# A change to a kernel

A Trainium2 kernel in raw Bass. Each change is traced through the code before it is run; then its result is given, and at the end why.

## The inputs

From the reference program:

~~~python
kernel_name = 'mk_lm_tower_d2_tok_ids256_r4_5f1791'
~~~

The reference program's inputs, by name, type and shape:

~~~text
x: int32 [128, 128]
fside_BS_outcomes: float32 [128, 128]
fside_BS_timestamps: float32 [128, 128]
L0_tok_h_q: float32 [25000, 64]
L0_tok_W_o: float32 [1]
L0_tok_W_dt: float32 [1]
L0_tok_W_proj_w: float32 [64, 66]
L0_tok_W_proj_b: float32 [64]
L0_tok_ln_g: float32 [64]
L0_tok_ln_b: float32 [64]
L0_attn_E: float32 [64, 256]
L0_attn_Dx: float32 [256, 64]
L0_attn_Dy: float32 [256, 64]
L0_ffn_gamma: float32 [64]
L0_ffn_beta: float32 [64]
L0_ffn_Wr: float32 [64, 8]
L0_ffn_br: float32 [8]
L0_ffn_W1: float32 [8, 64, 128]
L0_ffn_b1: float32 [8, 128]
L0_ffn_W2: float32 [8, 128, 64]
L0_ffn_b2: float32 [8, 64]
L1_attn_Wq: float32 [64, 64]
L1_attn_bq: float32 [64]
L1_attn_Wk: float32 [64, 64]
L1_attn_bk: float32 [64]
L1_attn_Wv: float32 [64, 64]
L1_attn_bv: float32 [64]
L1_attn_Wo: float32 [64, 64]
L1_attn_bo: float32 [64]
L1_ffn_Wg: float32 [64, 8]
L1_ffn_bg: float32 [8]
L1_ffn_W1: float32 [8, 64, 256]
L1_ffn_b1: float32 [8, 256]
L1_ffn_W2: float32 [8, 256, 64]
L1_ffn_b2: float32 [8, 64]
~~~

## The kernel

This version passes the check below. Parts that the changes do not touch are left out, as marked.

~~~python
from contextlib import ExitStack
import concourse.bass as bass
from concourse import mybir
ALU = mybir.AluOpType
ACT = mybir.ActivationFunctionType
AX = mybir.AxisListType
F32 = mybir.dt.float32
F32R = mybir.dt.float32r
I32 = mybir.dt.int32
U32 = mybir.dt.uint32
P = 128
G = 4
D = 64
N = 256
NCH = N // P
NE = 8
GT = G * P
EPS = 1e-5
DECAY = 0.97
TINY = 1e-12
LAYERS = 2
class Order:
    def __init__(self, eng, sem):
        self.eng, self.sem, self.n = eng, sem, 0
    def one(self):
        self.n += 1
        return 1
    def restart(self):
        if self.n:
            self.eng.wait_ge(self.sem, self.n)
            self.eng.sem_clear(self.sem)
            self.n = 0
class Weights:
    pass
def tower(nc, a, out):
    B = a["x"].shape[0]
    NG = B // G
    TOK = B * P
    NQ = a["L0_tok_h_q"].shape[0]
    H1 = a["L1_ffn_W1"].shape[2]
    ctx = ExitStack()
    with ctx:
        def sb(name, shape, dt=F32):
            return ctx.enter_context(nc.sbuf_tensor(name, shape, dt))
        def ps(name, shape):
            return ctx.enter_context(nc.psum_tensor(name, shape, F32))
        def sem(name):
            return ctx.enter_context(nc.semaphore(name))
        w = Weights()
        w.h_all = sb("h_all", [P, B, D])
        w.gates = [nc.dram_tensor(f"gates{layer}", (NE, TOK), F32).ap() for layer in range(2)]
# ... lines 52 to 56 left out
        w.wproj = sb("wproj", [D + 3, D])
# ... lines 58 to 61 left out
        w.sel_in = sb("sel_in", [P, G, G])
        w.sel_out = sb("sel_out", [G, G, P])
# ... lines 64 to 89 left out
def _setup(nc, a, w, B, NQ, stage):
    def sb(name, shape, dt=F32):
        return stage.enter_context(nc.sbuf_tensor(name, shape, dt))
    def sem(name):
        return stage.enter_context(nc.semaphore(name))
    bank = [stage.enter_context(nc.psum_tensor(f"st_bank{i}", [P, 512], F32)) for i in range(7)]
# ... lines 96 to 119 left out
    def row(ap, n):
        return ap.rearrange("(o d) -> o d", o=1).broadcast_to([n, ap.shape[0]])
    def col(ap):
        return ap.rearrange("(d o) -> d o", o=1)
# ... lines 124 to 153 left out
        rows = slice(half * D, half * D + D)
# ... lines 155 to 165 left out
    ALL = 16 * len(loads)
    with nc.Block() as block:
        @block.sync
        def _(sp):
            with nc.allow_non_contiguous_dma(reason="small weights, once"):
                for dst, src in loads[0::2]:
                    sp.dma_start(dst, src).then_inc(loaded, 16)
        @block.gpsimd
        def _(pool):
            own = Order(pool, g_order)
            nc.gpsimd.memset(w.ident[:], 1.0).then_inc(g_order, own.one())
            nc.gpsimd.memset(w.sel_in[:], 1.0).then_inc(g_order, own.one())
            nc.gpsimd.memset(w.sel_out[:], 1.0).then_inc(g_order, own.one())
            nc.gpsimd.memset(w.mhalf[:], -0.5).then_inc(g_order, own.one())
            nc.gpsimd.memset(w.eps[:], EPS).then_inc(g_order, own.one())
            nc.gpsimd.iota(w.iota_e[:], pattern=[[1, NE]], base=0, channel_multiplier=0,
                           allow_small_or_imprecise_dtypes=True).then_inc(g_order, own.one())
            nc.gpsimd.iota(lnmask[:], pattern=[[1, P]], base=-1, channel_multiplier=-1,
                           allow_small_or_imprecise_dtypes=True).then_inc(g_order, own.one())
            nc.gpsimd.memset(slot[:], DECAY).then_inc(g_order, own.one())
            pool.wait_ge(g_order, own.n)
            nc.gpsimd.affine_select(out=w.ident[:], in_=w.ident[:], compare_op=ALU.is_equal, fill=0.0,
# ... lines 188 to 190 left out
            nc.gpsimd.affine_select(out=w.sel_out[:], in_=w.sel_out[:], compare_op=ALU.is_equal,
                                    fill=0.0, base=0, pattern=[[-1, G], [0, P]], channel_multiplier=1).then_inc(g_order, own.one())
            nc.gpsimd.tensor_scalar(w_full[:], lnmask[:], 0.0, None, ALU.max).then_inc(g_order, own.one())
            pool.wait_ge(g_order, own.n)
            nc.gpsimd.tensor_tensor(slot[:], slot[:], w_full[:], ALU.pow).then_inc(g_order, own.one())
# ... lines 196 to 220 left out
        def _(act):
            with nc.allow_non_contiguous_dma(reason="small weights, once"):
                for dst, src in loads[1::2]:
                    act.dma_start(dst, src).then_inc(loaded, 16)
            act.wait_ge(moved, 1)
            own = Order(act, a_order)
            nc.scalar.activation(logt[:], bank[6][:, 2 * P:3 * P], ACT.Abs).then_inc(a_order, own.one())
            act.wait_ge(a_order, own.n)
            nc.scalar.activation(w.feat_all[:, :, 1], logt[:], ACT.Ln, bias=1.0).then_inc(a_order, own.one())
            act.wait_ge(a_order, own.n)
            nc.scalar.activation(logt[:, 0:1], logt[:, 0:1], ACT.Copy).then_inc(made, 1)
        @block.vector
        def _(dve):
# ... lines 234 to 237 left out
            nc.vector.tensor_copy(natural[:, 0, :], idx_raw[:]).then_inc(built, 1)
            nc.vector.tensor_scalar(w.f0_wr[:], wr0[:], gamma[:, 0:1], None, ALU.mult).then_inc(order, own.one())
            nc.vector.tensor_copy(w.f1_w1_hi[:], w1b[:]).then_inc(order, own.one())
            dve.wait_ge(order, own.n)
            nc.vector.tensor_tensor(w.f1_w1_lo[:], w1b[:], w.f1_w1_hi[:].bitcast(F32), ALU.subtract).then_inc(order, own.one())
            dve.wait_ge(moved, 1)
            nc.vector.tensor_scalar(w.idx_all[:], bank[0][:, 0:P], 0.0, float(NQ - 1), ALU.max, ALU.min).then_inc(order, own.one())
            nc.vector.tensor_copy(w.feat_all[:, :, 0], bank[0][:, P:2 * P]).then_inc(order, own.one())
            for src, hi, lo in ((bank[1][:, 0:N], w.dx_hi, w.dx_lo), (bank[1][:, N:2 * N], w.dy_hi, w.dy_lo),
# ... lines 247 to 249 left out
                nc.vector.tensor_tensor(lo[:], src, hi[:].bitcast(F32), ALU.subtract).then_inc(order, own.one())
            nc.vector.tensor_copy(w.et[:], bank[2][:, 0:P].rearrange("p (c d) -> p c d", c=NCH)).then_inc(order, own.one())
            nc.vector.tensor_copy(w.wproj[0:D + 2, :], bank[2][0:D + 2, P:P + D]).then_inc(order, own.one())
            nc.vector.tensor_copy(w.wv2[:, D:D + 1], bank[3][:, 0:1]).then_inc(order, own.one())
            nc.vector.tensor_copy(w.wv2[:, D + 1:D + 2], bank[3][:, D:D + 1]).then_inc(order, own.one())
# ... lines 255 to 260 left out
            nc.vector.tensor_tensor(w.f0_br[:], bank[4][:, NE:2 * NE], w.f0_br[:], ALU.add).then_inc(order, own.one())
            nc.vector.tensor_scalar(w1a[:], w1a[:], gamma[:, 0:1], None, ALU.mult).then_inc(order, own.one())
            dve.wait_ge(order, own.n)
            nc.vector.tensor_copy(w.f0_w1_hi[:], w1a[:]).then_inc(order, own.one())
# ... lines 265 to 275 left out
            dve.wait_ge(order, own.n)
            nc.vector.tensor_scalar(w.feat_all[:], w.feat_all[:], -5.0, 5.0, ALU.max, ALU.min).then_inc(order, own.one())
            dve.wait_ge(order, own.n)
K = 8
def turns(eng, steps, NG, own):
    lanes = -(-steps // K)
    first = lanes - 1 + (lanes - 1) % 2
    def iteration(it, odd):
        for slot in range(K):
            for lane in reversed(range(lanes)):
                g = it - lane
                if lane * K + slot < steps and not (isinstance(g, int) and not 0 <= g < NG):
                    yield lane * K + slot, g, (odd + lane) % 2
        own.restart()
    for it in range(first):
        yield from iteration(it, it % 2)
    with eng.Fori(first // 2, NG // 2) as pair:
        for u in range(2):
            yield from iteration(pair * 2 + u, u)
    for it in range(NG, NG + lanes - 1):
        yield from iteration(it, it % 2)
def some(count):
    return not (isinstance(count, int) and count <= 0)
def held(eng, value):
    return value if isinstance(value, int) else eng.snap(value)
def parity_count(g, q, each):
    return each * (g // 2 + 1) if isinstance(g, int) else g * (each // 2) + (each - q * (each // 2))
def wide(ap, n):
    return ap.unsqueeze(2).to_broadcast([ap.shape[0], ap.shape[1], n])
def rows(ap, n):
    return ap.unsqueeze(1).to_broadcast([ap.shape[0], n, ap.shape[1]])
(GATHER, T1, PROJ, Z1, STATS2, E2, T2, U,
 S, R, GRAM, A, Z3, T3, Y, V,
 H1, STATS5, V5, Z5, T4, GATE, W, WB,
 _F24, _F25, _F26, F0, F1, F2, F3, F4,
 SUM, _L33, TF) = range(35)
def _layer0(nc, a, w, NG, stage, out):
    def sb(name, shape, dt=F32):
        return stage.enter_context(nc.sbuf_tensor(name, shape, dt))
    def ps(name, shape):
        return stage.enter_context(nc.psum_tensor(name, shape, F32))
    def sem(name):
        return stage.enter_context(nc.semaphore(name))
    xin = [sb(f"xin{q}", [P, G, D + 4]) for q in range(2)]
    idx_g = sb("idx_g", [P, 2, G], I32)
    xt = sb("xt", [D + 3, GT])
    st = {k: sb(f"st{k}", [P, G, 2]) for k in range(1, 6)}
    bn = {k: sb(f"bn{k}", [P, G, 6]) for k in range(1, 6)}
    ve = {k: sb(f"ve{k}", [P, G]) for k in range(1, 6)}
    rs = {k: sb(f"rs{k}", [P, G]) for k in range(1, 6)}
    nb = {k: sb(f"nb{k}", [P, G]) for k in range(1, 6)}
    z = {k: sb(f"z{k}", [P, G, D]) for k in range(1, 6)}
    vn = {k: sb(f"vn{k}", [P, G]) for k in (2, 5)}
    rn = {k: sb(f"rn{k}", [P, G]) for k in (2, 5)}
    rr5 = sb("rr5", [P, G])
    zg = sb("zg", [P, G, D])
    h0 = [sb(f"h0_{q}", [P, G, D]) for q in range(2)]
    h1 = sb("h1", [P, G, D])
    lnv = sb("lnv", [P, G, D])
    split = {k: sb(f"split{k}", [P, G, 2 * D], F32R) for k in (2, 3, 5)}
    et_in = sb("et_in", [P, GT], F32R)
    at_in = sb("at_in", [P, GT], F32R)
    xs = [sb(f"xs{q}", [P, GT], F32R) for q in range(2)]
    u = sb("u", [P, NCH, GT])
    usum = sb("usum", [P, GT])
    m_c, sig, r_c, s_c = (sb(n, [G, P]) for n in ("m_c", "sig", "r_c", "s_c"))
    ab = sb("ab", [P, GT])
    d_in = sb("d_in", [P, NCH, GT])
    x = sb("x", [P, NCH, GT])
    pm = sb("pm", [P, GT])
    y = sb("y", [P, NCH, GT])
    logits, top = sb("logits", [P, G, NE]), sb("top", [P, G, NE])
    ix, ixf = sb("ix", [P, G, NE], U32), sb("ixf", [P, G, 2])
    gap, th, wt2 = sb("gap", [P, G]), sb("th", [P, G]), sb("wt2", [P, G, 2])
    eq = sb("eq", [P, 2, G, NE])
    gate = sb("gate", [P, G, NE])
    gt = sb("gt", [G * NE, P])
    wb = [sb(f"wb{q}", [P, NE // 2, GT]) for q in range(2)]
# ... lines 354 to 356 left out
    p_t, p_tm, p_gr = ps("p_t", [P, 512]), ps("p_tm", [P, 2 * G, D]), ps("p_gr", [P, 512])
    p_u, p_h, p_y = ps("p_u", [P, NCH, GT]), ps("p_h", [P, 2, GT]), ps("p_y", [P, GT])
# ... lines 359 to 364 left out
    z_ready = {k: sem(f"z_ready{k}") for k in range(1, 6)}
# ... lines 366 to 370 left out
    in_ready = {k: sem(f"in_ready{k}") for k in (2, 3, 5)}
    u_psum, u_ready, usum_ready = sem("u_psum"), sem("u_ready"), sem("usum_ready")
    s_ready, r_ready, r_psum, ab_ready = sem("s_ready"), sem("r_ready"), sem("r_psum"), sem("ab_ready")
# ... lines 374 to 380 left out
    d_own, a_own, p_own, t_own, s_own = sem("d_own"), sem("a_own"), sem("p_own"), sem("t_own"), sem("s_own")
    ones_ready = sem("ones_ready")
    stored = sem("stored")
    NPAIR = NE // 2
    def ahead(g, n):
        return min(g + n, NG) if isinstance(g, int) else g + n
    def seqs(g):
        return w.h_all[:, bass.ds(g * G, G), :]
    with nc.Block() as block:
        @block.gpsimd
        def _(pool):
# ... lines 392 to 395 left out
            def power(k, src):
                nc.gpsimd.tensor_tensor(ve[k][:], src, w.eps[:], ALU.add).then_inc(p_own, own.one())
                pool.wait_ge(p_own, own.n)
            for step, g, q in turns(pool, TF + 1, NG, own):
# ... lines 400 to 411 left out
                if step in (PROJ, STATS2, A, V, STATS5):
                    k = {PROJ: 1, STATS2: 2, A: 3, V: 4, STATS5: 5}[step]
                    pool.wait_ge(stats[k], g + 1)
                    power(k, st[k][:, :, 1])
                    nc.gpsimd.tensor_tensor(rs[k][:], ve[k][:], w.mhalf[:], ALU.pow).then_inc(rstd[k], 1)
                if step == Z1:
                    pool.wait_ge(z_ready[1], g + 1)
                    nc.gpsimd.tensor_tensor(zg[:], z[1][:], rows(w.lng[:], G), ALU.mult).then_inc(p_own, own.one())
                    pool.wait_ge(p_own, own.n)
                    nc.gpsimd.tensor_tensor(h0[q][:], zg[:], rows(w.lnb[:], G), ALU.add).then_inc(h0_ready, 1)
                if step in (E2, V5):
                    k = {E2: 2, V5: 5}[step]
# ... lines 424 to 426 left out
                if step == T2:
                    pool.wait_ge(z_ready[2], g + 1)
                    pool.wait_ge(rn_ready[2], g + 1)
                    nc.gpsimd.tensor_tensor(lnv[:], z[2][:], wide(rn[2][:], D), ALU.mult).then_inc(lnv_ready, 1)
                if step == U:
                    pool.wait_ge(u_ready, g + 1)
                    nc.gpsimd.tensor_tensor(usum[:], u[:, 0, :], u[:, 1, :], ALU.add).then_inc(usum_ready, 1)
                if step in (F2, F3, F4, SUM):
                    p = {F2: 1, F3: 2, F4: 3, SUM: 4}[step] - 1
# ... lines 436 to 443 left out
        def _(pe):
            own = Order(pe, t_own)
            def transposes(src, width):
                for j in range(G):
                    last = nc.tensor.transpose(p_t[0:width, j * P:(j + 1) * P], src(j), w.ident[:])
                return last
            def stacked(dst, hi, lo, moving):
                nc.tensor.matmul(dst, hi, moving, start=True, stop=False)
                return nc.tensor.matmul(dst, lo, moving, start=False, stop=True)
            def down(g, p):
                pe.wait_ge(hid_ready, g * NE + (2 * p + 2))
                if some(g * NPAIR + p):
                    pe.wait_ge(part_ready, g * NPAIR + p)
                for half in range(2):
                    last = nc.tensor.matmul(p_y[half * D:half * D + D, :], w.f0_w2[:, 2 * p + half, 0, :],
                                            hid[:, p % 2, half, :], start=True, stop=True)
                last.then_inc(down_psum, 1)
            pe.wait_ge(ones_ready, 1)
            for step, g, q in turns(pe, TF + 1, NG, own):
                if step == T1:
                    pe.wait_ge(gathered[q], parity_count(g, q, 16 * G))
                    pe.wait_ge(feat_ready, g + 1)
                    transposes(lambda j: xin[q][:, j, 0:D + 3], D + 3).then_inc(t1_ready, 1)
                if step == PROJ:
                    pe.wait_ge(xt_ready, g + 1)
                    for j in range(G):
                        last = nc.tensor.matmul(p_tm[:, j, :], xt[:, j * P:(j + 1) * P], w.wproj[:],
                                                start=True, stop=True)
                    last.then_inc(proj_ready, 1)
                if step in (T2, T3, T4):
                    k = {T2: 2, T3: 3, T4: 5}[step]
                    pe.wait_ge(split_ready[k], g + 1)
                    transposes(lambda j: split[k][:, j, :].bitcast(F32), P).then_inc(t_ready[k], 1)
                if step == U:
                    pe.wait_ge(in_ready[2], g + 1)
                    for c in range(NCH):
                        cols = slice(c * P, (c + 1) * P)
                        last = stacked(p_u[:, c, :], w.dx_hi[:, cols], w.dx_lo[:, cols], et_in[:])
                    last.then_inc(u_psum, 1)
                if step == S:
                    pe.wait_ge(usum_ready, g + 1)
                    for j in range(G):
                        last = nc.tensor.matmul(p_gr[0:G, 0:P], w.sel_in[:, j, :], usum[:, j * P:(j + 1) * P],
                                                start=(j == 0), stop=(j == G - 1))
                    last.then_inc(s_ready, 1)
                if step == R:
                    pe.wait_ge(r_ready, g + 1)
                    for j in range(G):
                        last = nc.tensor.matmul(p_gr[:, j * P:(j + 1) * P], w.sel_out[:, j, :], r_c[:],
                                                start=True, stop=True)
                    last.then_inc(r_psum, 1)
                if step == GRAM:
                    pe.wait_ge(x_ready, g + 1)
                    for j in range(G):
                        tile = slice(j * P, (j + 1) * P)
                        for c in range(NCH):
                            last = nc.tensor.matmul(p_gr[:, tile], x[:, c, tile], x[:, c, tile],
                                                    start=(c == 0), stop=(c == NCH - 1))
                    last.then_inc(gram_ready, 1)
                if step == A:
                    pe.wait_ge(pm_ready, g + 1)
                    pe.wait_ge(lnv_ready, g + 1)
                    for j in range(G):
                        last = nc.tensor.matmul(p_gr[:, j * D:(j + 1) * D], pm[:, j * P:(j + 1) * P], lnv[:, j, :],
                                                start=True, stop=True)
                    last.then_inc(a_ready, 1)
                if step == Y:
                    pe.wait_ge(in_ready[3], g + 1)
                    for c in range(NCH):
                        cols = slice(c * P, (c + 1) * P)
                        last = stacked(p_u[:, c, :], w.dy_hi[:, cols], w.dy_lo[:, cols], at_in[:])
                    last.then_inc(y_psum, 1)
                if step == V:
                    pe.wait_ge(y_ready, g + 1)
                    for j in range(G):
                        for c in range(NCH):
                            last = nc.tensor.matmul(p_tm[:, j, :], y[:, c, j * P:(j + 1) * P], w.et[:, c, :],
                                                    start=(c == 0), stop=(c == NCH - 1))
                    last.then_inc(v_ready, 1)
                if step == GATE:
                    pe.wait_ge(in_ready[5], g + 1)
                    pe.wait_ge(z_ready[3], ahead(g, 2))
                    for j in range(G):
                        last = nc.tensor.matmul(p_gr[:, j * NE:(j + 1) * NE],
                                                xs[q][:, j * P:(j + 1) * P].bitcast(F32), w.f0_wr[:],
                                                start=True, stop=True)
                    last.then_inc(logit_psum, 1)
                if step == W:
                    pe.wait_ge(gate_ready, g + 1)
                    nc.tensor.transpose(p_gr[0:G * NE, 0:P], gate[:].rearrange("p g e -> p (g e)"),
                                        w.ident[:]).then_inc(gt_psum, 1)
                if step in (F0, F1, F2, F3, F4):
                    p = step - F0
                    if p:
                        down(g, p - 1)
# ... lines 539 to 543 left out
                if step == TF:
                    pe.wait_ge(acc_ready, g * (NPAIR - 1) + (NPAIR - 1))
                    pe.wait_ge(xt_ready, ahead(g, TF // K + 1))
                    transposes(lambda j: acc[:, j * P:(j + 1) * P], P).then_inc(tf_ready, 1)
        @block.scalar
        def _(act):
            own = Order(act, a_own)
            def normalise(k, src, scale, offset):
                for j in range(G):
                    last = nc.scalar.activation(z[k][:, j, :], src(j), ACT.Identity, scale=scale[:, j:j + 1],
                                                bias=offset[:, j:j + 1])
                last.then_inc(z_ready[k], 1)
            for step, g, q in turns(act, TF + 1, NG, own):
                if step == T1:
                    act.wait_ge(t1_ready, g + 1)
                    nc.scalar.activation(xt[:], p_t[0:D + 3, :], ACT.Identity).then_inc(xt_ready, 1)
                if step == Z1:
                    act.wait_ge(bias[1], g + 1)
                    normalise(1, lambda j: p_tm[:, j, :], rs[1], nb[1])
                if step == E2:
                    act.wait_ge(bias[2], g + 1)
                    normalise(2, lambda j: h0[q][:, j, :], rs[2], nb[2])
                if step == Z3:
                    act.wait_ge(bias[3], g + 1)
                    normalise(3, lambda j: p_gr[:, j * D:(j + 1) * D], rs[3], nb[3])
                if step == H1:
                    act.wait_ge(bias[4], g + 1)
                    normalise(4, lambda j: p_tm[:, j, :], rs[4], nb[4])
                if step == Z5:
                    act.wait_ge(bias[5], g + 1)
                    normalise(5, lambda j: h1[:, j, :], rr5, nb[5])
                if step in (T2, T3, T4):
                    k, dst = {T2: (2, et_in), T3: (3, at_in), T4: (5, xs[q])}[step]
                    act.wait_ge(t_ready[k], g + 1)
                    nc.scalar.activation(dst[:], p_t[:], ACT.Identity).then_inc(in_ready[k], 1)
                if step == U:
                    act.wait_ge(u_psum, g + 1)
                    nc.scalar.activation(u[:], p_u[:], ACT.Relu).then_inc(u_ready, 1)
                if step == R:
                    act.wait_ge(r_psum, g + 1)
                    nc.scalar.activation(ab[:], p_gr[:], ACT.Copy, scale=DECAY).then_inc(ab_ready, 1)
                if step == GATE:
                    act.wait_ge(gap_ready, g + 1)
                    nc.scalar.activation(th[:], gap[:], ACT.Tanh, scale=0.5).then_inc(th_ready, 1)
                if step == W:
                    act.wait_ge(gt_psum, g + 1)
                    if some(g * 16):
                        act.wait_ge(gt_stored, g * 16)
                    nc.scalar.activation(gt[:], p_gr[0:G * NE, 0:P], ACT.Identity).then_inc(a_own, own.one())
                    if some((g - 1) * NPAIR):
                        act.wait_ge(part_ready, (g - 1) * NPAIR)
                    act.wait_ge(a_own, own.n)
                    act.dma_start(w.gates[0][:, bass.ds(g * GT, GT)].rearrange("e (j t) -> j e t", j=G),
                                  gt[:]).then_inc(gt_stored, 16)
                if step in (F0, F1, F2, F3):
                    p = step - F0
                    for half in range(2):
# ... lines 601 to 605 left out
        def _(dve):
            own = Order(dve, d_own)
            def moments(k, src):
                for j in range(G):
                    last = nc.vector.bn_stats(bn[k][:, j, :], src(j))
                last.then_inc(d_own, own.one())
                dve.wait_ge(d_own, own.n)
                for j in range(G):
                    last = nc.vector.bn_aggr(st[k][:, j, :], bn[k][:, j, :])
                last.then_inc(stats[k], 1)
            def offset(k, scale):
                nc.vector.scalar_tensor_tensor(nb[k][:], st[k][:, :, 0], -1.0, scale[:], ALU.mult,
                                               ALU.mult).then_inc(bias[k], 1)
            def normal_variance(k):
                nc.vector.tensor_tensor(vn[k][:], rs[k][:], rs[k][:], ALU.mult).then_inc(d_own, own.one())
                dve.wait_ge(d_own, own.n)
                nc.vector.tensor_tensor(vn[k][:], vn[k][:], st[k][:, :, 1], ALU.mult).then_inc(vn_ready[k], 1)
            def parts(k):
                nc.vector.tensor_copy(split[k][:, :, 0:D], z[k][:]).then_inc(d_own, own.one())
                dve.wait_ge(d_own, own.n)
                nc.vector.tensor_tensor(split[k][:, :, D:2 * D], z[k][:], split[k][:, :, 0:D].bitcast(F32),
                                        ALU.subtract).then_inc(split_ready[k], 1)
            for step, g, q in turns(dve, TF + 1, NG, own):
                if step == PROJ:
                    dve.wait_ge(proj_ready, g + 1)
                    moments(1, lambda j: p_tm[:, j, :])
                if step == STATS2:
                    dve.wait_ge(h0_ready, g + 1)
                    moments(2, lambda j: h0[q][:, j, :])
                if step == A:
                    dve.wait_ge(a_ready, g + 1)
                    moments(3, lambda j: p_gr[:, j * D:(j + 1) * D])
                if step == V:
                    dve.wait_ge(v_ready, g + 1)
                    moments(4, lambda j: p_tm[:, j, :])
                if step == STATS5:
                    dve.wait_ge(h1_ready, g + 1)
                    moments(5, lambda j: h1[:, j, :])
                if step in (Z1, E2, Z3, H1):
                    k = {Z1: 1, E2: 2, Z3: 3, H1: 4}[step]
                    dve.wait_ge(rstd[k], g + 1)
# ... lines 647 to 649 left out
                if step == V5:
                    dve.wait_ge(rstd[5], g + 1)
                    normal_variance(5)
                if step == Z5:
                    dve.wait_ge(rn_ready[5], g + 1)
                    nc.vector.tensor_tensor(rr5[:], rs[5][:], rn[5][:], ALU.mult).then_inc(d_own, own.one())
                    dve.wait_ge(d_own, own.n)
                    offset(5, rr5)
                if step in (T2, T3, T4):
                    k = {T2: 2, T3: 3, T4: 5}[step]
                    dve.wait_ge(z_ready[k], g + 1)
                    parts(k)
                if step == S:
                    dve.wait_ge(s_ready, g + 1)
                    nc.vector.tensor_copy(s_c[:], p_gr[0:G, 0:P]).then_inc(d_own, own.one())
                    dve.wait_ge(d_own, own.n)
                    nc.vector.tensor_tensor_scan(sig[:], s_c[:], s_c[:], 0.0, ALU.max, ALU.max).then_inc(d_own, own.one())
                    dve.wait_ge(d_own, own.n)
                    nc.vector.tensor_scalar(sig[:], sig[:], 1.0 / TINY, 1.0, ALU.mult, ALU.min).then_inc(d_own, own.one())
                    dve.wait_ge(d_own, own.n)
                    nc.vector.tensor_copy(m_c[:, 0:1], s_c[:, 0:1]).then_inc(d_own, own.one())
                    for _ in range(3):
                        nc.vector.scalar_tensor_tensor(m_c[:, 1:P], sig[:, 0:P - 1], DECAY, s_c[:, 1:P],
                                                       ALU.mult, ALU.add).then_inc(d_own, own.one())
                        dve.wait_ge(d_own, own.n)
                        nc.vector.tensor_scalar(sig[:], m_c[:], 1.0 / TINY, 1.0, ALU.mult, ALU.min).then_inc(d_own, own.one())
                        dve.wait_ge(d_own, own.n)
                    nc.vector.scalar_tensor_tensor(m_c[:, 1:P], sig[:, 0:P - 1], DECAY, s_c[:, 1:P],
                                                   ALU.mult, ALU.add).then_inc(d_own, own.one())
                    dve.wait_ge(d_own, own.n)
                    nc.vector.tensor_scalar(m_c[:], m_c[:], TINY, None, ALU.max).then_inc(d_own, own.one())
                    dve.wait_ge(d_own, own.n)
                    nc.vector.reciprocal(r_c[:], m_c[:]).then_inc(r_ready, 1)
                if step == R:
                    dve.wait_ge(ab_ready, g + 1)
                    nc.vector.tensor_tensor(d_in[:], u[:], rows(p_gr[:], NCH), ALU.mult).then_inc(d_own, own.one())
                    dve.wait_ge(d_own, own.n)
                    for c in range(NCH):
                        for j in range(G):
                            tile = slice(j * P, (j + 1) * P)
                            last = nc.vector.tensor_tensor_scan(x[:, c, tile], ab[:, tile], d_in[:, c, tile], 0.0,
                                                                ALU.mult, ALU.add)
                    last.then_inc(x_ready, 1)
                if step == GRAM:
                    dve.wait_ge(gram_ready, g + 1)
                    nc.vector.tensor_tensor(pm[:].rearrange("p (j t) -> p j t", j=G),
                                            p_gr[:].rearrange("p (j t) -> p j t", j=G),
                                            rows(w.decay[:], G), ALU.mult).then_inc(pm_ready, 1)
                if step == Y:
                    dve.wait_ge(y_psum, g + 1)
                    nc.vector.scalar_tensor_tensor(y[:], p_u[:], 0.0, x[:], ALU.max, ALU.mult).then_inc(y_ready, 1)
                if step == H1:
                    dve.wait_ge(z_ready[4], g + 1)
                    nc.vector.tensor_tensor(h1[:], h0[q][:], z[4][:], ALU.add).then_inc(h1_ready, 1)
                    nc.vector.tensor_tensor(seqs(g), h0[q][:], z[4][:], ALU.add).then_inc(d_own, own.one())
                if step == GATE:
                    dve.wait_ge(logit_psum, g + 1)
                    nc.vector.tensor_tensor(logits[:], p_gr[:, 0:G * NE].rearrange("p (j e) -> p j e", j=G),
                                            rows(w.f0_br[:], G), ALU.add).then_inc(d_own, own.one())
                    dve.wait_ge(d_own, own.n)
                    for j in range(G):
                        last = nc.vector.max(top[:, j, :], logits[:, j, :])
                    last.then_inc(d_own, own.one())
                    dve.wait_ge(d_own, own.n)
                    nc.vector.tensor_tensor(gap[:], top[:, :, 0], top[:, :, 1], ALU.subtract).then_inc(gap_ready, 1)
                    for j in range(G):
                        last = nc.vector.max_index(ix[:, j, :], top[:, j, :], logits[:, j, :])
                    last.then_inc(d_own, own.one())
                    dve.wait_ge(d_own, own.n)
                    nc.vector.tensor_copy(ixf[:], ix[:, :, 0:2]).then_inc(d_own, own.one())
                    dve.wait_ge(d_own, own.n)
                    for k in range(2):
                        nc.vector.tensor_tensor(eq[:, k, :, :], rows(w.iota_e[:], G), wide(ixf[:, :, k], NE),
                                                ALU.is_equal).then_inc(d_own, own.one())
                if step == W:
                    dve.wait_ge(th_ready, g + 1)
                    nc.vector.tensor_scalar(wt2[:, :, 0], th[:], 0.5, 0.5, ALU.mult, ALU.add).then_inc(d_own, own.one())
                    nc.vector.tensor_scalar(wt2[:, :, 1], th[:], -0.5, 0.5, ALU.mult, ALU.add).then_inc(d_own, own.one())
                    dve.wait_ge(d_own, own.n)
                    for k in range(2):
                        nc.vector.tensor_tensor(eq[:, k, :, :], eq[:, k, :, :], wide(wt2[:, :, k], NE),
                                                ALU.mult).then_inc(d_own, own.one())
                    dve.wait_ge(d_own, own.n)
                    nc.vector.tensor_tensor(gate[:], eq[:, 0, :, :], eq[:, 1, :, :], ALU.add).then_inc(gate_ready, 1)
                if step in (F1, F2, F3, F4):
                    p = step - F1
                    dve.wait_ge(down_psum, g * NPAIR + (p + 1))
                    if p == 0:
# ... lines 738 to 771 left out
def _layer1(nc, a, w, NG, stage, out):
    def sb(name, shape, dt=F32):
        return stage.enter_context(nc.sbuf_tensor("l1_" + name, shape, dt))
    def ps(name, shape):
        return stage.enter_context(nc.psum_tensor("l1_" + name, shape, F32))
    def sem(name):
        return stage.enter_context(nc.semaphore("l1_" + name))
# ... lines 779 to 781 left out
    rs = {k: sb(f"rs{k}", [P, G]) for k in range(2)}
    nb = {k: sb(f"nb{k}", [P, G]) for k in range(2)}
# ... lines 784 to 806 left out
    p_t, p_sc, p_gr = ps("p_t", [P, 512]), ps("p_sc", [P, 512]), ps("p_gr", [P, 512])
# ... lines 808 to 811 left out
    z_ready = {k: sem(f"z_ready{k}") for k in range(2)}
    split_ready = {k: sem(f"split_ready{k}") for k in range(2)}
    t_ready = {k: sem(f"t_ready{k}") for k in range(2)}
    in_ready = {k: sem(f"in_ready{k}") for k in range(2)}
# ... lines 816 to 824 left out
    d_own, a_own, p_own, t_own, s_own = sem("d_own"), sem("a_own"), sem("p_own"), sem("t_own"), sem("s_own")
    stored = sem("stored")
    NPAIR = NE // 2
    CH = w.f1_w2.shape[2]
    NST = NPAIR * CH
    assert M_FLAST == M_F0 + NST
    H1 = CH * P
    def seqs(g):
        return w.h_all[:, bass.ds(g * G, G), :]
    def ahead(g, n):
        return min(g + n, NG) if isinstance(g, int) else g + n
    with nc.Block() as block:
        @block.gpsimd
        def _(pool):
            own = Order(pool, p_own)
            for step, g, q in turns(pool, M_TF + 1, NG, own):
                if step in (L_STATS, M_STATS):
# ... lines 842 to 844 left out
                    pool.wait_ge(p_own, own.n)
                    nc.gpsimd.tensor_tensor(rs[k][:], ve[k][:], w.mhalf[:], ALU.pow).then_inc(rstd[k], 1)
                if step == L_T:
                    pool.wait_ge(z_ready[0], g + 1)
                    nc.gpsimd.tensor_tensor(seqs(g), seqs(g), rows(w.bo[:], G), ALU.add).then_inc(hb_ready, 1)
                if M_F0 + 2 < step <= M_SUM and (step - M_F0) % CH == 1 % CH:
                    p = (step - M_F0) // CH - 1
# ... lines 852 to 858 left out
        def _(pe):
            own = Order(pe, t_own)
            def transposes(src):
                for j in range(G):
                    last = nc.tensor.transpose(p_t[:, j * P:(j + 1) * P], src(j), w.ident[:])
                return last
            def stacked(dst, hi, lo, moving):
                nc.tensor.matmul(dst, hi, moving, start=True, stop=False)
                return nc.tensor.matmul(dst, lo, moving, start=False, stop=True)
            for step, g, q in turns(pe, M_TF + 1, NG, own):
                if step in (L_T, M_T):
                    k = (L_T, M_T).index(step)
                    pe.wait_ge(split_ready[k], g + 1)
                    if k:
                        pe.wait_ge(in_ready[0], ahead(g, 2))
                    transposes(lambda j: split[k][:, j, :].bitcast(F32)).then_inc(t_ready[k], 1)
                if step == L_QKV:
                    pe.wait_ge(in_ready[0], g + 1)
                    stacked(p_sc[:], w.wqk_hi[:], w.wqk_lo[:], xa[:]).then_inc(qk_psum, 1)
                    for j in range(G):
# ... lines 879 to 888 left out
                if step == L_PT:
                    pe.wait_ge(prob_ready, g + 1)
                    transposes(lambda j: prob[:, j * P:(j + 1) * P]).then_inc(pt_psum, 1)
                if step == L_OUT:
                    pe.wait_ge(pt_ready, g + 1)
# ... lines 894 to 898 left out
                if step == M_GATE:
                    pe.wait_ge(in_ready[1], g + 1)
                    pe.wait_ge(v_ready, ahead(g, 2))
                    for j in range(G):
                        last = nc.tensor.matmul(p_gr[:, j * NE:(j + 1) * NE],
# ... lines 904 to 930 left out
                if step == M_TF:
                    pe.wait_ge(acc_ready, g * (NPAIR - 1) + (NPAIR - 1))
                    pe.wait_ge(pt_ready, ahead(g, M_TF // K))
                    transposes(lambda j: acc[q][:, j * P:(j + 1) * P]).then_inc(tf_ready, 1)
        @block.scalar
        def _(act):
            own = Order(act, a_own)
            for step, g, q in turns(act, M_TF + 1, NG, own):
                if step in (L_Z, M_Z):
# ... lines 940 to 942 left out
                    if step == L_Z:
                        offset = offset0
                        nc.scalar.activation(offset0[:], nb[0][:], ACT.Identity).then_inc(a_own, own.one())
                        act.wait_ge(a_own, own.n)
                    for j in range(G):
                        src = h3[:, j, :] if k else w.h_all[:, bass.ds(g * G + j, 1), :]
                        last = nc.scalar.activation(z[k][:, j, :], src, ACT.Identity, scale=rs[k][:, j:j + 1],
                                                    bias=offset[:, j:j + 1])
                    last.then_inc(z_ready[k], 1)
                if step in (L_T, M_T):
                    k, dst = ((0, xa), (1, xs[q]))[step == M_T]
                    act.wait_ge(t_ready[k], g + 1)
                    nc.scalar.activation(dst[:], p_t[:], ACT.Identity).then_inc(in_ready[k], 1)
                if step == L_QKV:
                    act.wait_ge(qk_psum, g + 1)
# ... lines 958 to 968 left out
                if step == M_GATE:
                    act.wait_ge(gap_ready, g + 1)
                    nc.scalar.activation(th[:], gap[:], ACT.Tanh, scale=0.5).then_inc(th_ready, 1)
                if step == M_W:
                    act.wait_ge(gt_psum, g + 1)
                    if some(g * 16):
                        act.wait_ge(gt_stored, g * 16)
                    nc.scalar.activation(gt[:], p_gr[0:G * NE, 0:P], ACT.Identity).then_inc(a_own, own.one())
                    if some((g - 1) * NPAIR):
                        act.wait_ge(part_ready, (g - 1) * NPAIR)
# ... lines 979 to 991 left out
        def _(dve):
            own = Order(dve, d_own)
            for step, g, q in turns(dve, M_TF + 1, NG, own):
# ... lines 995 to 1011 left out
                if step in (L_T, M_T):
                    k = (L_T, M_T).index(step)
                    dve.wait_ge(z_ready[k], g + 1)
                    nc.vector.tensor_copy(split[k][:, :, 0:D], z[k][:]).then_inc(d_own, own.one())
                    dve.wait_ge(d_own, own.n)
                    nc.vector.tensor_tensor(split[k][:, :, D:2 * D], z[k][:], split[k][:, :, 0:D].bitcast(F32),
                                            ALU.subtract).then_inc(split_ready[k], 1)
                if step == L_QKV:
                    dve.wait_ge(qk_psum, g + 1)
                    nc.vector.tensor_scalar(kt[:], p_sc[D:P, :], w.bqk[D:P, :], None, ALU.add).then_inc(k_ready, 1)
                    dve.wait_ge(v_psum, g + 1)
                    nc.vector.tensor_tensor(vp[:], p_gr[:, 0:G * (D + 2)].rearrange("p (j d) -> p j d", j=G),
                                            rows(w.bv2[:], G), ALU.add).then_inc(v_ready, 1)
                if step == L_SCORE:
                    dve.wait_ge(score_psum, g + 1)
                    nc.vector.reduce_max(top_s[:], p_sc[:].rearrange("p (j t) -> p j t", j=G), AX.X).then_inc(d_own, own.one())
                    dve.wait_ge(d_own, own.n)
                    nc.vector.tensor_scalar(nmax[:], top_s[:], -float(D) ** -0.5, None, ALU.mult).then_inc(top_ready, 1)
                if step == L_PT:
                    dve.wait_ge(prob_ready, g + 1)
                    nc.vector.reciprocal(inv[:], total[:]).then_inc(d_own, own.one())
                    dve.wait_ge(v_ready, g + 1)
                    nc.vector.tensor_scalar(live[:], vp[:, :, D:D + 2], 0.0, None, ALU.not_equal).then_inc(d_own, own.one())
                    dve.wait_ge(d_own, own.n)
                    nc.vector.tensor_tensor(coef[:], live[:, :, 0], live[:, :, 1], ALU.mult).then_inc(d_own, own.one())
# ... lines 1037 to 1047 left out
                if step == M_GATE:
                    dve.wait_ge(logit_psum, g + 1)
                    nc.vector.tensor_tensor(logits[:], p_gr[:, 0:G * NE].rearrange("p (j e) -> p j e", j=G),
                                            rows(w.f1_br[:], G), ALU.add).then_inc(d_own, own.one())
                    dve.wait_ge(d_own, own.n)
                    for j in range(G):
# ... lines 1054 to 1110 left out
def kernel(**inputs):
# ... lines 1112 to 1117 left out
    for name, value in inputs.items():
        value = _np.ascontiguousarray(value)
        arrays[f"in_{name}"] = value
        aps[name] = nc.dram_tensor(f"in_{name}", value.shape, _mybir.dt.from_np(value.dtype), kind="ExternalInput").ap()
    shape = (*inputs["x"].shape, inputs["L0_tok_h_q"].shape[1])
    out = nc.dram_tensor("out", shape, _mybir.dt.float32, kind="ExternalOutput").ap()
# ... lines 1124 to 1126 left out
~~~

## The check

Each version is built for the chip and then run in the instruction-level simulator with its race detector on. The run must end, and the outputs must be finite and agree with the reference within bounds. A version can fail by a data race, a semaphore race, a deadlock, NaN or inf, wrong values, a read of memory that it has not written, or a refusal by the build. The simulator fills memory that was never written with NaN and refuses most reads of bytes that still belong to an earlier tile.

## Change 1, to the kernel above

~~~diff
--- before.py
+++ after.py
@@ -305,10 +305,11 @@
 def rows(ap, n):
     return ap.unsqueeze(1).to_broadcast([ap.shape[0], n, ap.shape[1]])
 (GATHER, T1, PROJ, Z1, STATS2, E2, T2, U,
- S, R, GRAM, A, Z3, T3, Y, V,
- H1, STATS5, V5, Z5, T4, GATE, W, WB,
- _F24, _F25, _F26, F0, F1, F2, F3, F4,
- SUM, _L33, TF) = range(35)
+ _8, S, _10, R, GRAM, A, Z3, T3,
+ Y, V, H1, STATS5, V5, Z5, _22, _23,
+ T4, GATE, W, F0, F1, F2, F3, F4,
+ SUM, _33, TF) = range(35)
+WB = W
 def _layer0(nc, a, w, NG, stage, out):
     def sb(name, shape, dt=F32):
         return stage.enter_context(nc.sbuf_tensor(name, shape, dt))
@@ -338,7 +339,8 @@
     xs = [sb(f"xs{q}", [P, GT], F32R) for q in range(2)]
     u = sb("u", [P, NCH, GT])
     usum = sb("usum", [P, GT])
-    m_c, sig, r_c, s_c = (sb(n, [G, P]) for n in ("m_c", "sig", "r_c", "s_c"))
+    m_c, grow, r_c, s_c, rate = (sb(n, [G, P]) for n in ("m_c", "grow", "r_c", "s_c", "rate"))
+    sig = sb("sig", [G, P + 1])
     ab = sb("ab", [P, GT])
     d_in = sb("d_in", [P, NCH, GT])
     x = sb("x", [P, NCH, GT])
@@ -467,12 +469,16 @@
                 if step == PROJ:
                     pe.wait_ge(xt_ready, g + 1)
                     for j in range(G):
-                        last = nc.tensor.matmul(p_tm[:, j, :], xt[:, j * P:(j + 1) * P], w.wproj[:],
+                        last = nc.tensor.matmul(p_u[:, 1, j * D:(j + 1) * D], xt[:, j * P:(j + 1) * P], w.wproj[:],
                                                 start=True, stop=True)
                     last.then_inc(proj_ready, 1)
                 if step in (T2, T3, T4):
                     k = {T2: 2, T3: 3, T4: 5}[step]
                     pe.wait_ge(split_ready[k], g + 1)
+                    if step == T3:
+                        pe.wait_ge(in_ready[2], ahead(g, 2))
+                    if step == T4:
+                        pe.wait_ge(in_ready[3], ahead(g, 2))
                     transposes(lambda j: split[k][:, j, :].bitcast(F32), P).then_inc(t_ready[k], 1)
                 if step == U:
                     pe.wait_ge(in_ready[2], g + 1)
@@ -483,13 +489,13 @@
                 if step == S:
                     pe.wait_ge(usum_ready, g + 1)
                     for j in range(G):
-                        last = nc.tensor.matmul(p_gr[0:G, 0:P], w.sel_in[:, j, :], usum[:, j * P:(j + 1) * P],
+                        last = nc.tensor.matmul(p_u[0:G, 0, 0:P], w.sel_in[:, j, :], usum[:, j * P:(j + 1) * P],
                                                 start=(j == 0), stop=(j == G - 1))
                     last.then_inc(s_ready, 1)
                 if step == R:
                     pe.wait_ge(r_ready, g + 1)
                     for j in range(G):
-                        last = nc.tensor.matmul(p_gr[:, j * P:(j + 1) * P], w.sel_out[:, j, :], r_c[:],
+                        last = nc.tensor.matmul(p_u[:, 0, j * P:(j + 1) * P], w.sel_out[:, j, :], r_c[:],
                                                 start=True, stop=True)
                     last.then_inc(r_psum, 1)
                 if step == GRAM:
@@ -522,7 +528,6 @@
                     last.then_inc(v_ready, 1)
                 if step == GATE:
                     pe.wait_ge(in_ready[5], g + 1)
-                    pe.wait_ge(z_ready[3], ahead(g, 2))
                     for j in range(G):
                         last = nc.tensor.matmul(p_gr[:, j * NE:(j + 1) * NE],
                                                 xs[q][:, j * P:(j + 1) * P].bitcast(F32), w.f0_wr[:],
@@ -559,7 +564,7 @@
                     nc.scalar.activation(xt[:], p_t[0:D + 3, :], ACT.Identity).then_inc(xt_ready, 1)
                 if step == Z1:
                     act.wait_ge(bias[1], g + 1)
-                    normalise(1, lambda j: p_tm[:, j, :], rs[1], nb[1])
+                    normalise(1, lambda j: p_u[:, 1, j * D:(j + 1) * D], rs[1], nb[1])
                 if step == E2:
                     act.wait_ge(bias[2], g + 1)
                     normalise(2, lambda j: h0[q][:, j, :], rs[2], nb[2])
@@ -581,7 +586,7 @@
                     nc.scalar.activation(u[:], p_u[:], ACT.Relu).then_inc(u_ready, 1)
                 if step == R:
                     act.wait_ge(r_psum, g + 1)
-                    nc.scalar.activation(ab[:], p_gr[:], ACT.Copy, scale=DECAY).then_inc(ab_ready, 1)
+                    nc.scalar.activation(ab[:], p_u[:, 0, :], ACT.Copy, scale=DECAY).then_inc(ab_ready, 1)
                 if step == GATE:
                     act.wait_ge(gap_ready, g + 1)
                     nc.scalar.activation(th[:], gap[:], ACT.Tanh, scale=0.5).then_inc(th_ready, 1)
@@ -625,10 +630,13 @@
                 dve.wait_ge(d_own, own.n)
                 nc.vector.tensor_tensor(split[k][:, :, D:2 * D], z[k][:], split[k][:, :, 0:D].bitcast(F32),
                                         ALU.subtract).then_inc(split_ready[k], 1)
+            nc.vector.memset(rate[:], DECAY / TINY).then_inc(d_own, own.one())
+            nc.vector.memset(sig[:, 0:1], 0.0).then_inc(d_own, own.one())
+            dve.wait_ge(d_own, own.n)
             for step, g, q in turns(dve, TF + 1, NG, own):
                 if step == PROJ:
                     dve.wait_ge(proj_ready, g + 1)
-                    moments(1, lambda j: p_tm[:, j, :])
+                    moments(1, lambda j: p_u[:, 1, j * D:(j + 1) * D])
                 if step == STATS2:
                     dve.wait_ge(h0_ready, g + 1)
                     moments(2, lambda j: h0[q][:, j, :])
@@ -661,28 +669,19 @@
                     parts(k)
                 if step == S:
                     dve.wait_ge(s_ready, g + 1)
-                    nc.vector.tensor_copy(s_c[:], p_gr[0:G, 0:P]).then_inc(d_own, own.one())
-                    dve.wait_ge(d_own, own.n)
-                    nc.vector.tensor_tensor_scan(sig[:], s_c[:], s_c[:], 0.0, ALU.max, ALU.max).then_inc(d_own, own.one())
-                    dve.wait_ge(d_own, own.n)
-                    nc.vector.tensor_scalar(sig[:], sig[:], 1.0 / TINY, 1.0, ALU.mult, ALU.min).then_inc(d_own, own.one())
-                    dve.wait_ge(d_own, own.n)
-                    nc.vector.tensor_copy(m_c[:, 0:1], s_c[:, 0:1]).then_inc(d_own, own.one())
-                    for _ in range(3):
-                        nc.vector.scalar_tensor_tensor(m_c[:, 1:P], sig[:, 0:P - 1], DECAY, s_c[:, 1:P],
-                                                       ALU.mult, ALU.add).then_inc(d_own, own.one())
-                        dve.wait_ge(d_own, own.n)
-                        nc.vector.tensor_scalar(sig[:], m_c[:], 1.0 / TINY, 1.0, ALU.mult, ALU.min).then_inc(d_own, own.one())
-                        dve.wait_ge(d_own, own.n)
-                    nc.vector.scalar_tensor_tensor(m_c[:, 1:P], sig[:, 0:P - 1], DECAY, s_c[:, 1:P],
-                                                   ALU.mult, ALU.add).then_inc(d_own, own.one())
+                    nc.vector.tensor_scalar(grow[:], p_u[0:G, 0, 0:P], DECAY / TINY, None, ALU.mult).then_inc(d_own, own.one())
+                    nc.vector.tensor_copy(s_c[:], p_u[0:G, 0, 0:P]).then_inc(d_own, own.one())
+                    dve.wait_ge(d_own, own.n)
+                    nc.vector.tensor_tensor_scan(sig[:, 1:P + 1], rate[:], grow[:], 0.0, ALU.mult, ALU.add).then_inc(d_own, own.one())
+                    dve.wait_ge(d_own, own.n)
+                    nc.vector.scalar_tensor_tensor(m_c[:], sig[:, 0:P], DECAY, s_c[:], ALU.min, ALU.add).then_inc(d_own, own.one())
                     dve.wait_ge(d_own, own.n)
                     nc.vector.tensor_scalar(m_c[:], m_c[:], TINY, None, ALU.max).then_inc(d_own, own.one())
                     dve.wait_ge(d_own, own.n)
                     nc.vector.reciprocal(r_c[:], m_c[:]).then_inc(r_ready, 1)
                 if step == R:
                     dve.wait_ge(ab_ready, g + 1)
-                    nc.vector.tensor_tensor(d_in[:], u[:], rows(p_gr[:], NCH), ALU.mult).then_inc(d_own, own.one())
+                    nc.vector.tensor_tensor(d_in[:], u[:], rows(p_u[:, 0, :], NCH), ALU.mult).then_inc(d_own, own.one())
                     dve.wait_ge(d_own, own.n)
                     for c in range(NCH):
                         for j in range(G):
@@ -712,6 +711,7 @@
                     last.then_inc(d_own, own.one())
                     dve.wait_ge(d_own, own.n)
                     nc.vector.tensor_tensor(gap[:], top[:, :, 0], top[:, :, 1], ALU.subtract).then_inc(gap_ready, 1)
+                if step == W:
                     for j in range(G):
                         last = nc.vector.max_index(ix[:, j, :], top[:, j, :], logits[:, j, :])
                     last.then_inc(d_own, own.one())
@@ -721,7 +721,6 @@
                     for k in range(2):
                         nc.vector.tensor_tensor(eq[:, k, :, :], rows(w.iota_e[:], G), wide(ixf[:, :, k], NE),
                                                 ALU.is_equal).then_inc(d_own, own.one())
-                if step == W:
                     dve.wait_ge(th_ready, g + 1)
                     nc.vector.tensor_scalar(wt2[:, :, 0], th[:], 0.5, 0.5, ALU.mult, ALU.add).then_inc(d_own, own.one())
                     nc.vector.tensor_scalar(wt2[:, :, 1], th[:], -0.5, 0.5, ALU.mult, ALU.add).then_inc(d_own, own.one())
~~~

### Trace

1. The diff, hunk by hunk.
 - Step table: S 9, R 11, GRAM 12, A 13, Z3 14, T3 15, Y 16, V 17, H1 18, STATS5 19, V5 20, Z5 21, T4 24, GATE 25, W 26, F0..F4 27..31, SUM 32, TF 34; `WB = W`.
 - SBUF: `grow`, `rate` of [4,128], and `sig` of [4,129].
 - PE PROJ: output moves from `p_tm` to `p_u[:, 1, ...]`.
 - PE T3 and T4: new waits on `in_ready[2]` and `in_ready[3]`.
 - PE S and R: outputs move from `p_gr` to `p_u[.., 0, ..]`.
 - PE GATE: the wait on `z_ready[3]` goes.
 - ACT Z1 and R: read `p_u`.
 - DVE: two memsets before the loop, PROJ moments from `p_u`, and S as a linear scan with a clip.
 - DVE R reads `p_u[:, 0, :]`; `max_index`, `ixf` and `eq` move from GATE to W.

2. Order of one iteration. K is 8 and there are 35 steps, so lanes = 5 and `first` = 4, as before. Within a slot the older lane comes first. The new order is:
 - slot 0: SUM(it-4), T4(it-3), Y(it-2), GATHER(it)
 - slot 1: GATE(it-3), V(it-2), S(it-1), T1(it)
 - slot 2: TF(it-4), W(it-3), H1(it-2), PROJ(it)
 - slot 3: F0(it-3), STATS5(it-2), R(it-1), Z1(it)
 - slot 4: F1, V5, GRAM(it-1), STATS2(it)
 - slot 5: F2, Z5, A(it-1), E2(it)
 - slot 6: F3, Z3(it-1), T2(it)
 - slot 7: F4(it-3), T3(it-1), U(it)

3. `p_t`. T3(it-1) waits `in_ready[2]` at it+1, which is T2(it), the user just before it. T4(it-3) waits `in_ready[3]` at it-1, which is T3(it-2), the last one. T1(it) follows GATE(it-3), whose `pe.wait_ge(in_ready[5], g + 1)` covers the read of T4. TF waits `xt_ready` at it+1, which is T1(it). The reader of TF lies in left-out lines, so its order against T2 cannot be settled here. The printed transitions close.

4. `p_gr`, with the removed GATE wait. Can GATE(it-3) overwrite A(it-2) while ACT still reads it in Z3? PE has already waited in T4 for `in_ready[3]` at it-1, and ACT raises that in T3(it-2), after Z3(it-2) on its strict FIFO queue and behind the chain `z_ready[3]`, `split_ready[3]`, `t_ready[3]`. In the prologue at it=2, where T4 is absent, GATE is absent too. GRAM(it-1) needs `x_ready`, which follows `ab_ready`, raised after ACT's W read. A needs `pm_ready`. All close.

5. `p_u`, bank 0 and bank 1, later users first. S(it-1) follows V(it-2) on PE, and V waits `y_ready`, so DVE's Y read has ended. R waits `r_ready`, after DVE's reads of S. PROJ(it) comes after that same V. U(it) comes after GRAM's `x_ready`, which covers DVE's R read, and after `in_ready[2]` for `it`, which covers Z1's read of bank 1. These close.

6. The remaining transition is U(it-1) in slot 7 followed by Y(it-2) in slot 0. U writes both banks: `last = stacked(p_u[:, c, :], w.dx_hi[:, cols], ...)`, then `u_psum`. ACT reads both: `nc.scalar.activation(u[:], p_u[:], ACT.Relu).then_inc(u_ready, 1)`. Y writes both banks again: `stacked(p_u[:, c, :], w.dy_hi[:, cols], ...)`. Which wait puts Y after the Relu? Y has only `pe.wait_ge(in_ready[3], g + 1)`.

7. By hand at it=2, in static prologue code (taking NG as at least 2). Iteration 1 slot 7 on PE: T3(0), with `in_ready[2]` at 2, then U(1), whose wait on 2 is already met. Iteration 2 slot 0 on PE: SUM(-2) and T4(-1) are skipped because g is negative, then Y(0), waiting for `in_ready[3]` to reach 1. ACT in iteration 1 slot 7 does T3(0), which makes `in_ready[3]` 1, and only afterwards U(1). So the value 1 arrives before the Relu of U(1) starts. PE runs U(1)'s matmuls and goes directly into Y(0)'s `start=True` matmul on `p_u[:, 0, :]`, while ACT needs that same completion (`u_psum` = 2) to begin reading 1024 columns. Nothing holds PE back. `own.restart()` on PE waits on nothing here, since F steps have not begun and the printed PE steps never call `own.one()`.

8. Could another chain reach `u_ready` before Y in the steady loop? T4(it-3) waits `split_ready[5]`. DVE raises it after `z_ready[5]`, from ACT's Z5(it-3) in slot 5 of iteration it-1, before ACT's U(it-1). DVE has no printed wait on `u_ready`. Pool waits for `u_ready` in U, but PE sees that first through `usum_ready` in S(it-1), now in slot 1, after Y. In the old table S was 8 (slot 0) and Y was 14 (slot 6), so the wait for `usum_ready` preceded Y. That protection has been passed over. Left-out F lines cannot help at it=2.

9. Consequence. The Trainium skill's PSUM page says a TensorE write and a ScalarE read on one bank and quadrant at once raise a collision and must be guarded by a semaphore per bank. Here both the bytes and the banks are shared. It is a write-after-read race, and u(1) may also take values of Y(0).

10. DVE scan. `sig[:, 0]` is memset to 0 and never overwritten, since the scan writes columns 1 to 128. `rate` and `grow` are written and waited for before being read. With x' = 0.97e12 * x + grow, a sum near 1 gives about 1e12, 1e24, 1e36, then inf in fp32. `ALU.min` with DECAY brings it back to 0.97, `rate` is nonzero and the sums come from Relu outputs, so inf never meets 0 or a subtraction. Outputs stay finite; an inf in `sig` is a side risk if intermediates are policed. The clip matches `0.97 * min(m / TINY, 1)` in effect: once large, the unclipped value stays large; while small, both obey the same recurrence.

11. `max_index` in W reads `top` and `logits` of the same g, on DVE, before the next GATE; the existing `d_own` waits travel with it. `h0[q]`: H1(it-2) on DVE precedes PROJ(it) and its `d_own` wait, hence Pool's write in Z1(it). `WB` and its gate loads are left out, and are not judged.

12. Weighing. The U(it-1) to Y(it-2) transition on `p_u` is unordered on every iteration from it=2 and is nearly certain to overlap there, since PE has no work between. The infinite `sig` values come earlier but are clipped, so they rank below. The forecast is a data race on the PSUM banks of `p_u` between PE's Y matmuls and ACT's U activation.

Verdict before the run: it fails with a data race (chance of passing: 8 in 100).

### Result

The version produced NaN or inf.

~~~text
NonfiniteError: sig has 496 nonfinite elements, 96.875%
~~~

## Trying a fix

Step 10 foresaw it: `rate` at 0.97e12 overflows `sig`; 496 is 96.875% of 512 elements. The scan needs factor 1, plus one clipped refinement for masses below `TINY`. The race of steps 6 and 7 also needs closing: Y must wait for `u_ready`.

~~~diff
--- before.py
+++ after.py
@@ -516,4 +516,5 @@
                 if step == Y:
                     pe.wait_ge(in_ready[3], g + 1)
+                    pe.wait_ge(u_ready, ahead(g, 2))
                     for c in range(NCH):
                         cols = slice(c * P, (c + 1) * P)
@@ -631,5 +632,5 @@
                 nc.vector.tensor_tensor(split[k][:, :, D:2 * D], z[k][:], split[k][:, :, 0:D].bitcast(F32),
                                         ALU.subtract).then_inc(split_ready[k], 1)
-            nc.vector.memset(rate[:], DECAY / TINY).then_inc(d_own, own.one())
+            nc.vector.memset(rate[:], 1.0).then_inc(d_own, own.one())
             nc.vector.memset(sig[:, 0:1], 0.0).then_inc(d_own, own.one())
             dve.wait_ge(d_own, own.n)
@@ -674,4 +675,8 @@
                     dve.wait_ge(d_own, own.n)
                     nc.vector.tensor_tensor_scan(sig[:, 1:P + 1], rate[:], grow[:], 0.0, ALU.mult, ALU.add).then_inc(d_own, own.one())
+                    dve.wait_ge(d_own, own.n)
+                    nc.vector.scalar_tensor_tensor(m_c[:], sig[:, 0:P], DECAY, s_c[:], ALU.min, ALU.add).then_inc(d_own, own.one())
+                    dve.wait_ge(d_own, own.n)
+                    nc.vector.tensor_scalar(sig[:, 1:P + 1], m_c[:], DECAY / TINY, DECAY, ALU.mult, ALU.min).then_inc(d_own, own.one())
                     dve.wait_ge(d_own, own.n)
                     nc.vector.scalar_tensor_tensor(m_c[:], sig[:, 0:P], DECAY, s_c[:], ALU.min, ALU.add).then_inc(d_own, own.one())
~~~

With `rate` at 1 the scan is a running sum of `grow`, far below the fp32 limit, and the refinement is capped at `DECAY`. Y's new wait names U of the next group, which precedes it on both PE and ACT, so no cycle arises. Only long runs of masses far below `TINY` could differ from the original. The left-out F, TF and WB lines under the new table remain the main risk. Chance of passing: 77 in 100.

The patched version passed the check.

The run confirms that `sig` stays finite and the values agree; the patched version was not run on a chip. The patch cures the overflow but gives up the single unrefined scan, and `rate` now holds only ones. Y's new wait rests on the code, as no run showed the race. "Only long runs of masses far below `TINY` could differ" is false: three successive sums below about 1e-24, the first above zero and every earlier one zero, suffice.

## Why change 1 failed

The deciding rule is the check's: its failure list has NaN or inf, and the run shows that this covers `sig`, an intermediate buffer. Before the change each product was clipped in its own instruction, `1.0 / TINY, 1.0, ALU.mult, ALU.min`, so no large value was multiplied again. By fp32 arithmetic the later `ALU.min` gives the right result, so for this fault likely only the checker objects (not run).

The trace in hindsight. Step 10 reached the cause and let it go, as "a side risk if intermediates are policed". The check's failure list names "NaN or inf" apart from the demand that the outputs be finite, and does not limit it to outputs, so an infinite intermediate had to be counted as a likely failure. Step 12 noted that `sig` comes earlier, yet ranked it below because it is clipped.

The order was countable. S for g=0 runs in iteration 1, slot 1. The race of steps 6 to 8 needs Y for g=0, in iteration 2, slot 0. The overflow also needs no particular timing.

The race reasoning holds on the printed lines, though the failing run stopped before showing it. Before the change, S preceded Y in the iteration, so `pe.wait_ge(usum_ready, g + 1)` put `u_ready` ahead of Y. The patched version closes it: `pe.wait_ge(u_ready, ahead(g, 2))` is 2 for g=0 with NG at least 2, and so waits for the Relu of U for g=1. Unrepaired, it would threaten a chip, by the PSUM page's collision rule.

To carry over. When a clipped recurrence is replaced by a linear scan with a clip afterwards, iterate the scan's own state over its full length against the fp32 limit. If the check polices intermediates, count an infinity there as a failure even when the next instruction clips it.
